# A change to a kernel

A Trainium2 kernel in raw Bass. Each change is traced through the code before it is run; then its result is given, and at the end why.

## The inputs

From the reference program:

~~~python
kernel_name = 'mk_seq_postln_d1_jaxref_r8_c23313'
_drawn_inputs = setup_inputs
def setup_inputs(seed: int=0):
    np.random.seed(seed)
    _w = jnp.asarray
    def _L0_attn_setup():
        import math
        import jax, jax.numpy as jnp
        import numpy as np
        B, C, D = (4, 256, 128)
        DQ = DV = 64
        H = 16
        key = jax.random.key(seed)
        kx, kq, kk, kv, kw = jax.random.split(key, 5)
        x = jax.random.normal(kx, (B, C, D), dtype=jnp.float32)
        Q = jax.random.normal(kq, (DQ, D, H), dtype=jnp.float32) / math.sqrt(D)
        K = jax.random.normal(kk, (DQ, D, H), dtype=jnp.float32) / math.sqrt(D)
        V = jax.random.normal(kv, (DV, D, H), dtype=jnp.float32) / math.sqrt(D)
        W = jax.random.normal(kw, (D, DV, H), dtype=jnp.float32) / math.sqrt(DV)
        return {'x': x, 'Q': Q, 'K': K, 'V': V, 'W': W}
    _L0_attn_in = _L0_attn_setup()
    def _L0_ffn_setup():
        import jax, jax.numpy as jnp
        import numpy as np
        B, T, C, H, E, K = (4, 128, 128, 512, 8, 2)
        key = jax.random.key(seed)
        ks = jax.random.split(key, 5)
        scale = 0.02
        return {'x': jax.random.normal(ks[0], (B, T, C), dtype=jnp.float32), 'Wg': jax.random.normal(ks[1], (C, E), dtype=jnp.float32) * scale, 'W1': jax.random.normal(ks[2], (E, C, H), dtype=jnp.float32) * scale, 'W3': jax.random.normal(ks[3], (E, C, H), dtype=jnp.float32) * scale, 'W2': jax.random.normal(ks[4], (E, H, C), dtype=jnp.float32) * scale}
    _L0_ffn_in = _L0_ffn_setup()
    _d = {'L0_attn_x': _L0_attn_in['x'], 'L0_attn_Q': _L0_attn_in['Q'], 'L0_attn_K': _L0_attn_in['K'], 'L0_attn_V': _L0_attn_in['V'], 'L0_attn_W': _L0_attn_in['W'], 'L0_ffn_Wg': _L0_ffn_in['Wg'], 'L0_ffn_W1': _L0_ffn_in['W1'], 'L0_ffn_W3': _L0_ffn_in['W3'], 'L0_ffn_W2': _L0_ffn_in['W2']}
    _x0 = _d['L0_attn_x']
    _d['L0_attn_x'] = jax.random.normal(jax.random.fold_in(jax.random.key(seed), 1), (32, 256, 128), dtype=_x0.dtype)
    del _x0
    return _d
def setup_inputs(seed=0):
    import zlib
    import numpy as np
    out = dict(_drawn_inputs(seed))
    spreads = {}
    factors = {'L0_attn_Q': 8.0,
     'L0_attn_K': 8.0,
     'L0_ffn_Wg': 7.786,
     'L0_ffn_W1': 6.866,
     'L0_ffn_W3': 6.826,
     'L0_ffn_W2': 6.834}
    for name, (base, spread) in spreads.items():
        noise = np.random.default_rng([zlib.crc32(name.encode()), seed]).standard_normal(out[name].shape)
        drawn = base * np.exp(spread * noise) if base else spread * noise
        out[name] = jnp.asarray(drawn.astype(out[name].dtype))
    for name, factor in factors.items():
        out[name] = (out[name] * factor).astype(out[name].dtype)
    return out
~~~

## The kernel

This version passes the check below. Parts that the changes do not touch are left out, as marked.

~~~python
from contextlib import ExitStack
import concourse.bass as bass
from concourse import mybir
F32 = mybir.dt.float32
F32R = mybir.dt.float32r
BF16 = mybir.dt.bfloat16
I32 = mybir.dt.int32
U32 = mybir.dt.uint32
ALU = mybir.AluOpType
ACT = mybir.ActivationFunctionType
AX = mybir.AxisListType
P = 128
BIG = 1.0e30
EPS = 1e-05
def wait_alone(eng, met, *waits):
    waits = [(s, c if isinstance(c, int) else eng.to_reg(c)) for s, c in waits]
    eng.wait_ge(met, 1)
    for s, c in waits:
        if not isinstance(c, int) or c > 0:
            eng.wait_ge(s, c)
def attention_phase(nc, ctx, keep, xT, x, wq, wk, wv, wz, wg, w1, w3, w2, x1_dram, slot_list):
    NB, C, D = x.shape
    N = NB * C
    E = wg.shape[1]
    F = w1.shape[2]
    GROUPS = 2 * (C // P) * 2
    H, HD = 16, 64
    NP = H // 2
    CHOOSE, ASSIGN, SCATTER = NP - 2, NP, NP
    U_LAG = 2
    UC = 8
    TC = C // P
    TRIPS = NB // 2
    SCALE = 1.0 / P
    RAW = 8
    REGION = N
    def sb(name, shape, dt=F32):
        return ctx.enter_context(nc.sbuf_tensor(name, shape, dt))
    def sem(name):
        return ctx.enter_context(nc.semaphore(name))
# ... lines 41 to 77 left out
    slot_f = sb("slot_f", [P, GROUPS])
    slot_u = sb("slot_u", [P, GROUPS], U32)
    entry = sb("entry", [P, GROUPS, 3], U32)
    entry_step = sb("entry_step", [P, GROUPS, 2], I32)
    blank = keep["w2"][:].rearrange("p e f -> p (e f)")[:, 0:slot_list.shape[0] // P * 3].bitcast(U32).rearrange("p (r w) -> p r w", w=3)
    region_i = sb("region_i", [P, E], I32)
    table = keep["table"]
    TILES = table.shape[2]
    region_f = sb("region_f", [P, E])
    used = sb("used", [P, E])
    used_i = sb("used_i", [P, E], I32)
    tiles_i = sb("tiles_i", [P, E], I32)
    tiles = sb("tiles", [P, E])
    upto = [sb(f"upto{i}", [P, E]) for i in range(2)]
    jump = sb("jump", [P, E])
    tile_i = sb("tile_i", [P, TILES], I32)
    tile_n = sb("tile_n", [P, TILES])
    past, past_j = (w_raw[:].rearrange("p a b -> p (a b)")[:, n * TILES * E:(n + 1) * TILES * E]
                    .rearrange("p (t e) -> p t e", e=E) for n in range(2))
    expert_f = sb("expert_f", [P, TILES])
    row_f = sb("row_f", [P, TILES])
    row_g = sb("row_g", [P, TILES])
    tri = sb("tri", [P, P], BF16)
    ones_b = sb("ones_b", [P, P], BF16)
    x1_cen = [sb(f"x1_cen{i}", [P, TC, D]) for i in range(2)]
    neghalf = sb("neghalf", [P, TC])
    eps = sb("eps", [P, TC])
    ident = keep["ident"]
    mask = sb("mask", [P, 2 * P])
    S = [ctx.enter_context(nc.psum_tensor(f"psS{i}", [P, 1024], F32)) for i in range(2)]
    T = ctx.enter_context(nc.psum_tensor("psT", [P, 512], F32))
    Z = [ctx.enter_context(nc.psum_tensor(f"psZ{i}", [P, 512], F32)) for i in range(2)]
    M = ctx.enter_context(nc.psum_tensor("psM", [P, 512], F32))
    WQK = [S[n // 2][:, n % 2 * 512:n % 2 * 512 + 512] for n in range(4)]
    WVZ = [T[:], Z[0][:], Z[1][:], M[:]]
    SCORES = [[(h * C, C), (2 * C + h * P, P)] for h in range(2)]
    BLOCKS = [[(2 * C + h * P, h * C, 0, 0), (h * C, h * C + P, 0, 1), (h * C + P, 2 * C + h * P, 1, 1)] for h in range(2)]
# ... lines 115 to 118 left out
    w_ready = sem("w_ready")
    consts = sem("consts")
    xt_landed = [sem(f"xt_landed{i}") for i in range(2)]
    xr_landed = [sem(f"xr_landed{i}") for i in range(2)]
# ... lines 123 to 148 left out
    lg_ready = sem("lg_ready")
    wg_landed = sem("wg_landed")
    route_step = sem("route_step")
    onehot_ready = sem("onehot_ready")
    gap_ready = sem("gap_ready")
    egap_ready = sem("egap_ready")
    prefix_done = sem("prefix_done")
    place_ready = sem("place_ready")
    entry_ready = sem("entry_ready")
    entry_next = sem("entry_next")
    table_step = sem("table_step")
    blank_ready = sem("blank_ready")
    lists_written = sem("lists_written")
    route_init = sem("route_init")
    f_landed = [sem(f"f_landed{i}") for i in range(RAW)]
    w2_landed = sem("w2_landed")
    f_hi_done = sem("f_hi_done")
    f_ready = sem("f_ready")
    x1_stored = [sem(f"x1_stored{i}") for i in range(2)]
    block = ctx.enter_context(nc.Block())
    def wait(eng, s, count):
        if not isinstance(count, int) or count > 0:
            eng.wait_ge(s, count)
    w_hi, w_lo, count = keep["w_hi"], keep["w_lo"], keep["count"]
    pieces = [(m, e) for m in range(2) for e in range(E)]
    def raw_piece(n):
        n %= RAW
        return w_raw[:, n // 2, (n % 2) * F:(n % 2 + 1) * F]
    class At:
        def __init__(self, i, k, first, last):
            self.i, self.k, self.first, self.last = i, k, first, last
            self.kb, self.hp = k // NP, k % NP
        def pair(self, off):
            return self.i * (2 * NP) + (self.k + off)
        def has(self, off):
            return (not self.first or self.k + off >= 0) and (not self.last or self.k + off < 2 * NP)
        def batch(self, off):
            return self.i * 2 + (self.kb + off)
        def has_batch(self, off):
            return (not self.first or self.kb + off >= 0) and (not self.last or self.kb + off < 2)
        def u_piece(self):
            off = 1 if self.hp >= U_LAG else 0
            if self.has_batch(off) and not (self.first and self.kb + off == 0):
                return off, (self.hp - U_LAG) % UC
            return None
        def has_route(self, hp):
            return self.k % (2 * NP) == hp and not (self.first and self.k < 2 * NP)
        def trip(self):
            return self.i + (self.k // (2 * NP) - 1)
        def hp_of(self, off):
            return (self.k + off) % NP
        def par(self, off):
            return (self.k + off) % 2
        def bpar(self, off):
            return (self.kb + off) % 2
    def trips(eng, step, tail):
        for k in range(2 * NP):
            step(At(0, k, True, False))
        with eng.Fori(1, TRIPS - 1) as i:
            for k in range(2 * NP):
                step(At(i, k, False, False))
        for k in range(2 * NP + tail):
            step(At(TRIPS - 1, k, False, True))
    DRAIN = 2 * NP
    @block.sync
    def _(sp):
        def load_xT(b, j):
            sp.dma_start(xT_raw[j][:], xT[bass.ds(b, 1)].rearrange("b p c -> p (b c)")).then_inc(xt_landed[j], 16)
        load_xT(0, 0)
        for dst, w in ((wk_raw, wk), (wq_raw, wq)):
            sp.dma_start(dst, w).then_inc(wqk_landed, 16)
        for dst, w in ((wv_raw, wv), (wz_raw, wz)):
            sp.dma_start(dst, w).then_inc(wvz_landed, 16)
        def load_x(b, j):
            sp.dma_start(x_res[j][:], x[bass.ds(b, 1)].rearrange("b (t p) d -> p (b t) d", p=P)).then_inc(xr_landed[j], 16)
        def step(at):
            if at.hp != 0:
                return
            if at.has_batch(2):
                wait(sp, xt_split, at.batch(1))
                load_xT(at.batch(2), at.bpar(2))
            if at.has_batch(-1):
                wait(sp, x1_ready, at.batch(0))
                sp.dma_start(x1_dram[bass.ds(at.batch(-1), 1)].rearrange("b (t p) d -> p (b t) d", p=P),
                             x1_cur[at.bpar(-1)][:]).then_inc(x1_stored[at.bpar(-1)], 16)
            if at.has_batch(1):
                wait(sp, r_ready, at.batch(0))
                load_x(at.batch(1), at.bpar(1))
        load_x(0, 0)
        load_xT(1, 1)
        sp.dma_start(wg_sb[:], wg).then_inc(wg_landed, 16)
        trips(sp, step, 1 + NP)
        for j in range(2):
            sp.wait_ge(x1_stored[j], 16 * TRIPS)
    @block.gpsimd
    def _(pool):
        nc.gpsimd.memset(ident[:], 0.0).then_inc(consts, 1)
        nc.gpsimd.memset(mask[:], 0.0).then_inc(consts, 1)
        nc.gpsimd.memset(tri[:], 1.0).then_inc(consts, 1)
        nc.gpsimd.memset(ones_b[:], 1.0).then_inc(consts, 1)
        nc.gpsimd.memset(neghalf[:], -0.5).then_inc(consts, 1)
        nc.gpsimd.memset(eps[:], EPS).then_inc(consts, 1)
        pool.wait_ge(consts, 6)
        nc.gpsimd.affine_select(out=ident[:], in_=ident[:], compare_op=ALU.not_equal, fill=1.0, base=0,
                                pattern=[[-1, P]], channel_multiplier=1).then_inc(consts, 1)
        nc.gpsimd.affine_select(out=mask[:, P:], in_=mask[:, P:], compare_op=ALU.is_ge, fill=BIG, base=0,
                                pattern=[[-1, P]], channel_multiplier=1).then_inc(consts, 1)
        nc.gpsimd.affine_select(out=tri[:], in_=tri[:], compare_op=ALU.is_gt, fill=0.0, base=0,
                                pattern=[[1, P]], channel_multiplier=-1).then_inc(consts, 1)
        rows = slot_list.shape[0] // P
        nc.gpsimd.memset(blank, 0).then_inc(blank_ready, 1)
        pool.wait_ge(blank_ready, 1)
        nc.gpsimd.iota(blank[:, :, 1], pattern=[[1, rows]], base=2 * N, channel_multiplier=rows).then_inc(blank_ready, 1)
        pool.wait_ge(blank_ready, 2)
        pool.dma_start(slot_list.rearrange("(p r) w -> p r w", r=rows), blank).then_inc(lists_written, 16)
        for w, choice in ((0, 0), (1, N)):
            nc.gpsimd.iota(entry[:, :, w].bitcast(I32), pattern=[[P, GROUPS // 2], [choice, 2]], base=-P * GROUPS // 2,
                           channel_multiplier=1).then_inc(route_init, 1)
        nc.gpsimd.iota(entry_step[:], pattern=[[0, GROUPS * 2]], base=P * GROUPS // 2, channel_multiplier=0).then_inc(route_init, 1)
        nc.gpsimd.iota(desc_i[:], pattern=[[0, GROUPS // 2], [-1, E]], base=E, channel_multiplier=0).then_inc(route_init, 1)
        nc.gpsimd.iota(region_i[:], pattern=[[REGION, E]], base=0, channel_multiplier=0).then_inc(route_init, 1)
        nc.gpsimd.iota(tile_i[:], pattern=[[1, TILES]], base=0, channel_multiplier=0).then_inc(route_init, 1)
        def load_piece(n):
            m, e = pieces[n]
            pool.dma_start(raw_piece(n), (w1, w3)[m][e]).then_inc(f_landed[n % RAW], 16)
        def split_piece(n):
            m, e = pieces[n]
            pool.wait_ge(f_hi_done, n + 1)
            nc.gpsimd.tensor_tensor(w_lo[m][:, e], raw_piece(n), w_hi[m][:, e].bitcast(F32), ALU.subtract).then_inc(f_ready, 1)
            if n + RAW < len(pieces):
                pool.wait_ge(f_ready, n + 1)
                load_piece(n + RAW)
        def written(t, g):
            return t * (GROUPS * 16) + (g + 1) * 16
        def advance(t):
            pool.wait_ge(lists_written, written(t, 0))
            places = entry[:, :, 0:2].bitcast(I32)
            nc.gpsimd.tensor_tensor(places, places, entry_step[:], ALU.add).then_inc(entry_next, 1)
        def scatter(t, g):
            wait_alone(pool, consts, (entry_ready, t + 1), (lists_written, written(t, g)))
            nc.gpsimd.indirect_dma_start(out=slot_list, out_offset=bass.IndirectOffsetOnAxis(ap=slot_u[:, g:g + 1], axis=0),
                                         in_=entry[:, g], in_offset=None).then_inc(lists_written, 16)
        def scale(at):
            n = at.pair(0)
            j = at.par(0)
            pool.wait_ge(rinv_done, n + 1)
            for c, (o, w) in enumerate(SCORES[0]):
                p = p_sb[j][:, o:o + 2 * w].rearrange("p (h k) -> p h k", h=2)
                last = nc.gpsimd.tensor_tensor(p, p, rinv[j][:, :, c:c + 1].to_broadcast([P, 2, w]), ALU.mult)
            last.then_inc(p_scaled, 1)
        def split(b, j, n_trip):
            pool.wait_ge(xt_landed[j], n_trip)
            wait(pool, scores_done, (b - 1) * NP)
            wait(pool, u_done, (b - 1) * UC)
            pool.wait_ge(xt_hi_done, b + 1)
            nc.gpsimd.tensor_tensor(xT_lo[j][:], xT_raw[j][:], xT_hi[j][:].bitcast(F32), ALU.subtract).then_inc(xt_split, 1)
        def step(at):
            if at.first and 2 * at.k < len(pieces):
                for n in (2 * at.k, 2 * at.k + 1):
                    split_piece(n)
            if at.has(0):
                scale(at)
            if at.has_route(CHOOSE):
                advance(at.trip())
            if at.k % (2 * NP) >= SCATTER and at.has_route(at.k % (2 * NP)):
                scatter(at.trip(), at.k % (2 * NP) - SCATTER)
            if at.hp == NP - 1 and at.has_batch(2):
                split(at.batch(2), at.bpar(2), (at.i + (at.kb + 2) // 2) * 16 + 16)
            if at.hp == 2 and at.has_batch(-1):
                j = at.bpar(-1)
                b = at.batch(-1)
                wait(pool, stats_done, b + 1)
                if not (at.first and at.kb < 3):
                    wait(pool, x1_stored[j], at.i * 16 + ((at.kb - 1) // 2) * 16)
                nc.gpsimd.tensor_tensor(veps[j][:], mv[j][:, :, 1], eps[:], ALU.add).then_inc(veps_done, 1)
                pool.wait_ge(veps_done, b + 1)
                nc.gpsimd.tensor_tensor(rstd[j][:], veps[j][:], neghalf[:], ALU.pow).then_inc(rstd_done, 1)
                pool.wait_ge(rstd_done, b + 1)
                nc.gpsimd.tensor_tensor(x1_cen[j][:], r_sb[j][:], mv[j][:, :, 0:1].to_broadcast([P, TC, D]),
                                        ALU.subtract).then_inc(cen_done, 1)
                pool.wait_ge(cen_done, b + 1)
                nc.gpsimd.tensor_tensor(x1_cur[j][:], x1_cen[j][:], rstd[j][:].unsqueeze(2).to_broadcast([P, TC, D]),
                                        ALU.mult).then_inc(x1_ready, 1)
        for n in range(RAW):
            load_piece(n)
        split(0, 0, 16)
        split(1, 1, 16)
        pool.wait_ge(lists_written, 16)
        for e in range(E):
            pool.dma_start(keep["w2"][:, e].rearrange("p (a c) -> p a c", c=D),
                           w2[e].rearrange("(a p) c -> p a c", p=P)).then_inc(w2_landed, 16)
        pool.wait_ge(w2_landed, 16 * E)
        trips(pool, step, DRAIN)
        pool.wait_ge(lists_written, written(TRIPS, 0))
    @block.scalar
    def _(act):
        def w_high(ready, products, hi, scale):
            act.wait_ge(ready, 1)
            for q, product in enumerate(products):
                nc.scalar.activation(hi[:, q * 512:q * 512 + 512], product, ACT.Copy, scale=scale).then_inc(w_hi_done, 1)
        def t_high(at, off):
            n = at.pair(off)
            act.wait_ge(t_done, n + 1)
            wait(act, scores_done, n - 1)
            nc.scalar.activation(t_hi[at.par(off)][:], T[:], ACT.Copy).then_inc(t_hi_done, 1)
        def xt_high(b, j, n_trip):
            act.wait_ge(xt_landed[j], n_trip)
            wait(act, scores_done, (b - 1) * NP)
            wait(act, u_done, (b - 1) * UC)
            nc.scalar.activation(xT_hi[j][:], xT_raw[j][:], ACT.Copy).then_inc(xt_hi_done, 1)
        def u_copy(b, j, c):
            act.wait_ge(u_done, b * UC + (c + 1))
            if c == 0:
                wait(act, z_step, (b - 1) * NP)
            t, quarter = c % 2, c // 2
            nc.scalar.activation(u_sb[j][:, t, quarter * 512:quarter * 512 + 512], M[:], ACT.Copy).then_inc(u_evac, 1)
        def step(at):
            if at.has(1):
                t_high(at, 1)
            if at.has(0):
                n = at.pair(0)
                j = at.par(0)
                wait(act, pT_done, n - 1)
                wait(act, rinv_done, n - 1)
                for c in range(2):
                    act.wait_ge(max_done, n * 4 + (c * 2 + 2))
                    for h in range(2):
                        o, w = SCORES[h][c]
                        nc.scalar.activation(p_sb[j][:, o:o + w], S[j][:, o:o + w], ACT.Exp, bias=nmax[j][:, h, c:c + 1],
                                             scale=-1.0, accum_out=rsum[j][:, h, c:c + 1]).then_inc(p_ready, 1)
            if at.first and 2 * at.k < len(pieces):
                for n in (2 * at.k, 2 * at.k + 1):
                    m, e = pieces[n]
                    act.wait_ge(f_landed[n % RAW], n // RAW * 16 + 16)
                    nc.scalar.activation(w_hi[m][:, e], raw_piece(n), ACT.Copy).then_inc(f_hi_done, 1)
            if at.hp == 4 and at.has_batch(-1):
                act.wait_ge(x1T_done, at.batch(0))
                wait(act, logits_done, at.batch(-1))
                nc.scalar.activation(x1T_sb[:], Z[at.bpar(-1)][:, 0:C], ACT.Copy).then_inc(x1T_evac, 1)
            if at.has_route(CHOOSE):
                act.wait_ge(gap_ready, at.trip() + 1)
                wait(act, entry_ready, at.trip())
                nc.scalar.activation(egap[:], gap[:], ACT.Exp).then_inc(egap_ready, 1)
            if at.hp == NP - 1 and at.has_batch(2):
                xt_high(at.batch(2), at.bpar(2), (at.i + (at.kb + 2) // 2) * 16 + 16)
            if at.u_piece():
                off, c = at.u_piece()
                u_copy(at.batch(off), at.bpar(off), c)
# ... lines 397 to 405 left out
    def _(dve):
        def w_low(products, hi, lo, scale, before):
            for q, product in enumerate(products):
                cols = slice(q * 512, q * 512 + 512)
                dve.wait_ge(w_hi_done, before + q + 1)
                nc.vector.scalar_tensor_tensor(out=lo[:, cols], in0=product, scalar=scale, in1=hi[:, cols].bitcast(F32),
                                               op0=ALU.mult, op1=ALU.subtract).then_inc(w_ready, 1)
        def t_low(at, off):
            j = at.par(off)
            dve.wait_ge(t_hi_done, at.pair(off + 1))
            nc.vector.tensor_tensor(t_lo[j][:], T[:], t_hi[j][:].bitcast(F32), ALU.subtract).then_inc(t_split, 1)
        w_low(WQK, wqk_hi, wqk_lo, -SCALE, 0)
        w_low(WVZ, wvz_hi, wvz_lo, 1.0 / H, 4)
        def step(at):
            if at.has(0):
                n = at.pair(0)
                j = at.par(0)
                wait_alone(dve, consts, (scores_done, n + 1), (p_ready, (n - 1) * 4))
                for c in range(2):
                    for h in range(2):
                        o, w = SCORES[h][c]
                        s_ap = S[j][:, o:o + w]
                        nc.vector.tensor_tensor_reduce(out=s_ap, in0=s_ap, in1=mask[:, 2 * P - w:], scale=1.0, scalar=3.0e38,
                                                       op0=ALU.add, op1=ALU.min, accum_out=nmax[j][:, h, c:c + 1]).then_inc(max_done, 1)
            if at.has(1):
                t_low(at, 1)
            if at.has(-1):
                n = at.pair(-1)
                j = at.par(-1)
                dve.wait_ge(pT_done, n + 1)
                wait(dve, z_step, n - 1)
                nc.vector.tensor_copy(pT_sb[j][:], S[j][:, 0:3 * C]).then_inc(pT_evac, 1)
            if at.has(0):
                n = at.pair(0)
                j = at.par(0)
                dve.wait_ge(p_ready, n * 4 + 4)
                wait(dve, p_scaled, n - 1)
                nc.vector.reciprocal(rinv[j][:], rsum[j][:]).then_inc(rinv_done, 1)
            if at.hp == 2 and at.has_batch(-1):
                b, j = at.batch(-1), at.bpar(-1)
                dve.wait_ge(z_step, at.batch(0) * NP)
                dve.wait_ge(xr_landed[j], (at.i + (at.kb - 1) // 2) * 16 + 16)
                wait(dve, x1_ready, b - 1)
                nc.vector.tensor_tensor(r_sb[j][:], Z[j][:, 0:TC * D].rearrange("p (t d) -> p t d", t=TC), x_res[j][:],
                                        ALU.add).then_inc(r_ready, 1)
                dve.wait_ge(r_ready, b + 1)
                for t in range(TC):
                    last = nc.vector.bn_stats(stats[j][:, t], r_sb[j][:, t])
                last.then_inc(bn_done, 1)
                wait_alone(dve, consts, (bn_done, b + 1))
                for t in range(TC):
                    last = nc.vector.bn_aggr(mv[j][:, t], stats[j][:, t])
                last.then_inc(stats_done, 1)
            if at.hp == 5 and at.has_batch(-1):
                jt = at.bpar(-1) * TC
                dve.wait_ge(logits_done, at.batch(0))
                nc.vector.tensor_copy(lg[:, jt:jt + TC], Z[at.bpar(-1)][:, 0:TC * E].rearrange("p (t e) -> p t e", e=E)).then_inc(lg_ready, 1)
            if at.has_route(CHOOSE):
                choose(at.trip())
            if at.has_route(ASSIGN):
                assign(at.trip(), Z[at.bpar(0)])
        T4 = GROUPS // 2
        STEPS = 16
        def choose(t):
            n = [0]
            def link(ins):
                n[0] += 1
                ins.then_inc(route_step, 1)
                dve.wait_ge(route_step, t * STEPS + n[0])
# ... lines 475 to 490 left out
        def assign(t, prefix):
            n = [11]
            def link(ins):
                n[0] += 1
                ins.then_inc(route_step, 1)
                dve.wait_ge(route_step, t * STEPS + n[0])
# ... lines 497 to 500 left out
            link(nc.vector.tensor_tensor(place[:], place[:], onehot[:].rearrange("p t c e -> p (t c) e"), ALU.mult))
            nc.vector.tensor_tensor(count[:], count[:], counts[:, GROUPS], ALU.add).then_inc(place_ready, 1)
            link(nc.vector.tensor_reduce(slot_f[:], place[:], AX.X, ALU.add))
            nc.vector.tensor_copy(slot_u[:], slot_f[:])
            dve.wait_ge(egap_ready, t + 1)
            link(nc.vector.tensor_scalar(egap1[:], egap[:], 1.0, None, ALU.add))
            w = entry[:].rearrange("p (t c) w -> p t c w", c=2)[:, :, :, 2].bitcast(F32)
            link(nc.vector.reciprocal(w[:, :, 0], egap1[:]))
            nc.vector.tensor_tensor(w[:, :, 1], w[:, :, 0], egap[:], ALU.mult).then_inc(entry_ready, 1)
            assert n[0] == STEPS
        def make_table():
            n = [0]
            def link(ins):
                n[0] += 1
                ins.then_inc(table_step, 1)
                dve.wait_ge(table_step, n[0])
            dve.wait_ge(place_ready, TRIPS)
            dve.wait_ge(f_ready, len(pieces))
            link(nc.vector.tensor_copy(region_f[:], region_i[:]))
            link(nc.vector.tensor_tensor(used[:], count[:], region_f[:], ALU.subtract))
            link(nc.vector.tensor_scalar(used_i[:], used[:], float(P - 1), None, ALU.add))
            link(nc.vector.tensor_scalar(tiles_i[:], used_i[:], P.bit_length() - 1, None, ALU.logical_shift_right))
            link(nc.vector.tensor_copy(tiles[:], tiles_i[:]))
            link(nc.vector.tensor_copy(upto[0][:], tiles[:]))
            for k, d in enumerate((1, 2, 4)):
                a, b = upto[k % 2], upto[(k + 1) % 2]
                nc.vector.tensor_copy(b[:, 0:d], a[:, 0:d])
                link(nc.vector.tensor_tensor(b[:, d:E], a[:, d:E], a[:, 0:E - d], ALU.add))
            total = upto[1]
            link(nc.vector.tensor_scalar(jump[:], tiles[:], -float(P), float(REGION), ALU.mult, ALU.add))
            link(nc.vector.tensor_copy(tile_n[:], tile_i[:]))
            link(nc.vector.tensor_tensor(past[:], tile_n[:].unsqueeze(2).to_broadcast([P, TILES, E]),
                                         total[:].unsqueeze(1).to_broadcast([P, TILES, E]), ALU.is_ge))
            nc.vector.tensor_reduce(expert_f[:], past[:], AX.X, ALU.add)
            link(nc.vector.tensor_tensor(past_j[:], past[:], jump[:].unsqueeze(1).to_broadcast([P, TILES, E]), ALU.mult))
            link(nc.vector.tensor_reduce(row_f[:], past_j[:], AX.X, ALU.add))
            link(nc.vector.scalar_tensor_tensor(out=row_g[:], in0=tile_n[:], scalar=float(P), in1=row_f[:], op0=ALU.mult, op1=ALU.add))
            nc.vector.tensor_scalar(table[:, 0], row_g[:], float(E * REGION), None, ALU.min)
            nc.vector.tensor_scalar(table[:, 1], expert_f[:], float(E - 1), None, ALU.min)
        dve.wait_ge(route_init, 6)
        nc.vector.tensor_copy(desc[:], desc_i[:]).then_inc(route_init, 1)
        nc.vector.tensor_copy(count[:], region_i[:]).then_inc(route_init, 1)
        dve.wait_ge(route_init, 8)
        t_low(At(0, 0, True, False), 0)
        trips(dve, step, DRAIN)
        make_table()
    @block.tensor
    def _(pe):
        def project(at, off):
            n = at.pair(off)
            cols = slice(at.hp_of(off) * P, at.hp_of(off) * P + P)
            b_off = (at.k + off) // NP - at.kb
            if at.hp_of(off) == 0:
# ... lines 554 to 556 left out
            for h in range(2):
                out = T[:, h * C:h * C + C]
                cols = slice((2 * at.hp_of(off) + h) * D, (2 * at.hp_of(off) + h + 1) * D)
                nc.tensor.matmul(out, wqk_hi[:, cols], xT_hi[j][:], start=True, stop=False)
                nc.tensor.matmul(out, wqk_hi[:, cols], xT_lo[j][:], start=False, stop=False)
# ... lines 562 to 603 left out
        def u_chunk(b, j, c):
# ... lines 605 to 610 left out
            nc.tensor.matmul(M[:], xT_lo[j][:, rows], wvz_hi[:, cols], start=False, stop=False)
            nc.tensor.matmul(M[:], xT_hi[j][:, rows], wvz_lo[:, cols], start=False, stop=True).then_inc(u_done, 1)
        def step(at):
            if at.has(0):
                scores(at)
            if at.has(1):
                project(at, 1)
            b, hp = at.batch(0), at.hp
            aux = Z[at.bpar(-1)]
            if hp == 4 and at.has_batch(-1):
                pe.wait_ge(x1_ready, b)
                j = at.bpar(-1)
                for t in range(TC):
                    last = nc.tensor.transpose(aux[:, t * P:t * P + P], x1_cur[j][:, t], ident[:])
                last.then_inc(x1T_done, 1)
            if hp == 5 and at.has_batch(-1):
                pe.wait_ge(x1T_evac, b)
                for t in range(TC):
                    last = nc.tensor.matmul(aux[:, t * E:t * E + E], x1T_sb[:, t * P:t * P + P], wg_sb[:], start=True, stop=True)
                last.then_inc(logits_done, 1)
            if at.has_route(ASSIGN):
                pe.wait_ge(onehot_ready, at.trip() + 1)
                aux = Z[at.bpar(0)]
                oh = onehot_b[:].rearrange("p t c e -> p (t c) e")
                nc.tensor.matmul(aux[:, 0:GROUPS * E], tri[:], oh.rearrange("p g e -> p (g e)"), start=True, stop=False,
                                 skip_group_check=True)
                for g in range(GROUPS):
                    last = nc.tensor.matmul(aux[:, (g + 1) * E:(GROUPS + 1) * E].rearrange("p (g e) -> p g e", e=E), ones_b[:],
                                            oh[:, g:g + 1].to_broadcast([P, GROUPS - g, E]), start=False,
                                            stop=(g == GROUPS - 1), skip_group_check=True)
                last.then_inc(prefix_done, 1)
            if at.has(-1):
                transpose_p(at, -1)
            if at.has(-2):
                values(at, -2)
            if at.u_piece():
                off, c = at.u_piece()
                u_chunk(at.batch(off), at.bpar(off), c)
        pe.wait_ge(consts, 9)
        for landed, done, products, left, right in ((wqk_landed, wqk_done, WQK, wk_raw, wq_raw),
                                                    (wvz_landed, wvz_done, WVZ, wv_raw, wz_raw)):
# ... lines 652 to 661 left out
def experts_phase(nc, ctx, keep, x1, slot_list, y, x1_all):
# ... lines 663 to 665 left out
    table, ident = keep["table"], keep["ident"]
    E, F = w1_hi.shape[1:]
    N = x1.shape[0] * x1.shape[1]
    D = x1.shape[2]
    A = F // P
    REGION = N
    RING = 8
    LAG = 5
    TILES = table.shape[2]
    TRIP = 2 * RING
    TRIPS = (TILES + RING) // TRIP
    assert TRIPS * TRIP == TILES + RING
    def sb(name, shape, dt=F32):
        return ctx.enter_context(nc.sbuf_tensor(name, shape, dt))
    def ps(name):
        return ctx.enter_context(nc.psum_tensor(name, [P, 512], F32))
    def sem(name):
        return ctx.enter_context(nc.semaphore(name))
    entry = [sb(f"slots{i}", [P, 3], U32) for i in range(RING)]
    xg = [sb(f"xg{i}", [P, D]) for i in range(RING)]
    xg_hi = [sb(f"xg_hi{i}", [P, P], F32R) for i in range(RING)]
    xg_lo = [sb(f"xg_lo{i}", [P, P], F32R) for i in range(RING)]
    gate = [sb(f"gate{i}", [P, F]) for i in range(2)]
    hid = [sb(f"hid{i}", [P, F]) for i in range(2)]
    hidT_sb = [sb(f"hidT_sb{i}", [P, F]) for i in range(2)]
    y_sb = [sb(f"y_sb{i}", [P, D]) for i in range(RING)]
    H1 = [ps(f"psH1{i}") for i in range(2)]
    H3 = [ps(f"psH3{i}") for i in range(2)]
    XT, HT, YO = ps("psXT"), ps("psHT"), ps("psYO")
    one = sb("one", [P, 1])
    one_silu = sb("one_silu", [P, 1])
    consts = sem("consts2")
    silu_loaded = sem("silu_loaded")
    x1_landed = sem("x1_landed")
    slots_landed = [sem(f"slots_landed{i}") for i in range(RING)]
    x_gathered = [sem(f"x_gathered{i}") for i in range(RING)]
    xT_done = sem("xT_done")
    xT_hi_done = sem("xT_hi_done")
    xT_split = sem("xT_split")
    up_done = sem("up_done")
    gate_done = sem("gate_done")
    hid_ready = sem("hid_ready")
    hidT_done = sem("hidT_done")
    hidT_evac = sem("hidT_evac")
    down_done = sem("down_done")
    y_ready = sem("y_ready")
    y_stored = sem("y_stored")
    block = ctx.enter_context(nc.Block())
    def wait(eng, s, value):
        if not isinstance(value, int) or value > 0:
            eng.wait_ge(s, value)
    class At:
        def __init__(self, i, k, first, last):
            self.i, self.k, self.first, self.last = i, k, first, last
        def tile(self, off):
            return self.i * TRIP + (self.k + off - RING)
        def has(self, off):
            return (not self.first or self.k + off >= RING) and (not self.last or self.k + off < TRIP)
        def ring(self, off, n=RING):
            return (self.k + off) % n
        def use(self, off):
            return self.i * 2 + ((self.k + off) // RING - 1)
    def trips(eng, step, tail=RING):
        for k in range(RING, TRIP):
            step(At(0, k, True, False))
        for k in range(TRIP):
            step(At(1, k, False, False))
        with eng.Fori(2, TRIPS - 1) as i:
            for k in range(TRIP):
                step(At(i, k, False, False))
        for k in range(TRIP + tail):
            step(At(TRIPS - 1, k, False, True))
    @block.sync
    def _(sp):
        def load_slots(at, off):
            r = at.ring(off)
            wait(sp, y_stored, (at.tile(off) - RING + 1) * 16)
            row = sp.value_load(table[0:1, 0, bass.ds(at.tile(off), 1)], min_val=0, max_val=E * REGION)
            sp.dma_start(entry[r][:], slot_list[bass.ds(row, P)]).then_inc(slots_landed[r], 16)
        trips(sp, lambda at: at.has(0) and load_slots(at, 0), 0)
        x1_tiles = x1.rearrange("b (t p) d -> p (b t) d", p=P)
        quarter = N // P // 4
        for n in range(4):
            part = slice(n * quarter, (n + 1) * quarter)
            sp.dma_start(x1_all[:, part], x1_tiles[:, part]).then_inc(x1_landed, 16)
        sp.wait_ge(x1_landed, 16 * 4)
    @block.gpsimd
    def _(pool):
        nc.gpsimd.memset(one[:], 1.0).then_inc(consts, 1)
        pool.wait_ge(consts, 1)
        def step(at):
            if at.has(-LAG):
                r = at.ring(-LAG)
                wait_alone(pool, consts, (y_ready, at.tile(1 - LAG)), (y_stored, at.tile(-LAG) * 16))
                nc.gpsimd.indirect_dma_start(out=y, out_offset=bass.IndirectOffsetOnAxis(ap=entry[r][:, 1:2], axis=0),
                                             in_=y_sb[r][:], in_offset=None).then_inc(y_stored, 16)
            if at.has(0):
                r = at.ring(0)
                wait_alone(pool, consts, (slots_landed[r], at.use(0) * 16 + 16), (xT_done, at.tile(0) - RING + 1))
                nc.gpsimd.indirect_dma_start(out=xg[r][:], out_offset=None, in_=x1.rearrange("b c d -> (b c) d"),
                                             in_offset=bass.IndirectOffsetOnAxis(ap=entry[r][:, 0:1], axis=0)
                                             ).then_inc(x_gathered[r], 16)
        trips(pool, step)
        pool.wait_ge(y_stored, TILES * 16)
    @block.scalar
    def _(act):
        def x_high(at, off):
            act.wait_ge(xT_done, at.tile(off + 1))
            wait(act, up_done, at.tile(off) - RING + 1)
            nc.scalar.activation(xg_hi[at.ring(off)][:], XT[:, 0:P], ACT.Copy).then_inc(xT_hi_done, 1)
        def step(at):
            if at.has(1):
                x_high(at, 1)
            if at.has(0):
                j = at.ring(0, 2)
                act.wait_ge(up_done, at.tile(1))
                wait(act, hid_ready, at.tile(-1))
                nc.scalar.activation(gate[j][:], H1[j][:], ACT.Silu).then_inc(gate_done, 1)
            if at.has(-2):
                act.wait_ge(down_done, at.tile(-1))
                wait(act, y_stored, (at.tile(-2) - RING + 1) * 16)
                r = at.ring(-2)
                nc.scalar.activation(y_sb[r][:], YO[:, 0:D], ACT.Copy, scale=entry[r][:, 2:3].bitcast(F32)).then_inc(y_ready, 1)
            if at.has(-1):
                j = at.ring(-1, 2)
                act.wait_ge(hidT_done, at.tile(0))
                wait(act, down_done, at.tile(-2))
                nc.scalar.activation(hidT_sb[j][:], HT[:], ACT.Copy).then_inc(hidT_evac, 1)
        act.wait_ge(consts, 1)
        nc.scalar.activation(one_silu[:], one[:], ACT.Silu).then_inc(silu_loaded, 1)
        x_high(At(0, RING, True, False), 0)
        trips(act, step)
    @block.vector
    def _(dve):
        def x_low(at, off):
            r = at.ring(off)
            dve.wait_ge(xT_hi_done, at.tile(off + 1))
            nc.vector.tensor_tensor(xg_lo[r][:], XT[:, 0:P], xg_hi[r][:].bitcast(F32), ALU.subtract).then_inc(xT_split, 1)
        def step(at):
            if at.has(1):
                x_low(at, 1)
            if at.has(0):
                j = at.ring(0, 2)
                dve.wait_ge(gate_done, at.tile(1))
                wait(dve, hidT_done, at.tile(-1))
                nc.vector.tensor_tensor(hid[j][:], H3[j][:], gate[j][:], ALU.mult).then_inc(hid_ready, 1)
        x_low(At(0, RING, True, False), 0)
        trips(dve, step)
    @block.tensor
    def _(pe):
        def transpose_x(at, off):
            r = at.ring(off)
            pe.wait_ge(x_gathered[r], at.use(off) * 16 + 16)
            wait(pe, xT_split, at.tile(off))
            nc.tensor.transpose(XT[:, 0:P], xg[r][:], ident[:]).then_inc(xT_done, 1)
        def expert(at, off):
            return pe.value_load(table[0:1, 1, bass.ds(at.tile(off), 1)], min_val=0, max_val=E - 1)
        def up(at, e):
            j, r = at.ring(0, 2), at.ring(0)
            e = bass.ds(e, 1)
            pe.wait_ge(xT_split, at.tile(1))
            wait(pe, hid_ready, at.tile(-1))
            for out, hi, lo in ((H1[j], w1_hi, w1_lo), (H3[j], w3_hi, w3_lo)):
                w_h, w_l = (w[:, e].rearrange("p e f -> p (e f)") for w in (hi, lo))
                nc.tensor.matmul(out[:], xg_hi[r][:], w_h, start=True, stop=False)
                nc.tensor.matmul(out[:], xg_lo[r][:], w_h, start=False, stop=False)
                last = nc.tensor.matmul(out[:], xg_hi[r][:], w_l, start=False, stop=True)
            last.then_inc(up_done, 1)
        def transpose_hid(at, off):
            j = at.ring(off, 2)
            pe.wait_ge(hid_ready, at.tile(off + 1))
            wait(pe, hidT_evac, at.tile(off))
            for a in range(A):
                last = nc.tensor.transpose(HT[:, a * P:a * P + P], hid[j][:, a * P:a * P + P], ident[:])
            last.then_inc(hidT_done, 1)
        def down(at, off, e):
            j = at.ring(off, 2)
            e = bass.ds(e, 1)
            pe.wait_ge(hidT_evac, at.tile(off + 1))
            wait(pe, y_ready, at.tile(off))
            w = w2[:, e].rearrange("p e f -> p (e f)")
            for a in range(A):
                last = nc.tensor.matmul(YO[:, 0:D], hidT_sb[j][:, a * P:a * P + P], w[:, a * D:a * D + D],
                                        start=(a == 0), stop=(a == A - 1))
            last.then_inc(down_done, 1)
        experts = {}
        def step(at):
            if at.k == 0:
                experts.clear()
                for off in (-2, -1):
                    if at.has(off):
                        experts[off] = expert(at, off)
            if at.has(0):
                experts[at.k] = expert(at, 0)
                up(at, experts[at.k])
            if at.has(1):
                transpose_x(at, 1)
            if at.has(-2):
                down(at, -2, experts[at.k - 2])
            if at.has(-1):
                transpose_hid(at, -1)
        transpose_x(At(0, RING, True, False), 0)
        trips(pe, step)
def finish_phase(nc, ctx, x1_all, y, out):
    NB, C, D = out.shape
    N = NB * C
    TB = 4
    STEPS = N // (P * TB)
    def sb(name, shape, dt=F32):
        return ctx.enter_context(nc.sbuf_tensor(name, shape, dt))
    def sem(name):
        return ctx.enter_context(nc.semaphore(name))
    R = 4
# ... lines 879 to 890 left out
    consts = sem("consts3")
# ... lines 892 to 901 left out
    block = ctx.enter_context(nc.Block())
    def rows(a, n):
        return a[n * P * TB:(n + 1) * P * TB].rearrange("(t p) d -> p t d", p=P)
    of = out.rearrange("b c d -> (b c) d")
    @block.sync
    def _(sp):
        for n in range(STEPS):
            r = n % R
            if n >= R:
                sp.wait_ge(sum2, n - R + 1)
            sp.dma_start(ya[r][:], rows(y, n)).then_inc(landed[r], 16)
            sp.dma_start(yb[r][:], rows(y[N:2 * N], n)).then_inc(landed[r], 16)
    @block.vector
    def _(dve):
        def shift(n):
            r = n % R
            dve.wait_ge(rs_done, n + 1)
            nc.vector.scalar_tensor_tensor(out=nm[r][:], in0=mv[r][:, :, 0], scalar=-1.0, in1=rs[r][:], op0=ALU.mult,
                                           op1=ALU.mult).then_inc(nm_done, 1)
        for n in range(STEPS):
            r = n % R
            dve.wait_ge(sum1, n + 1)
            if n >= R:
                dve.wait_ge(o_ready, n - R + 1)
            nc.vector.tensor_tensor(s2[r][:], s1[r][:], yb[r][:], ALU.add).then_inc(sum2, 1)
            dve.wait_ge(sum2, n + 1)
            for t in range(TB):
                last = nc.vector.bn_stats(st[r][:, t], s2[r][:, t])
            last.then_inc(st_done, 1)
            dve.wait_ge(st_done, n + 1)
            for t in range(TB):
                last = nc.vector.bn_aggr(mv[r][:, t], st[r][:, t])
            last.then_inc(mv_done, 1)
            if n:
                shift(n - 1)
        shift(STEPS - 1)
    @block.gpsimd
    def _(pool):
        nc.gpsimd.memset(neghalf[:], -0.5).then_inc(consts, 1)
        nc.gpsimd.memset(eps[:], EPS).then_inc(consts, 1)
        pool.wait_ge(consts, 2)
        def first_sum(n):
            r = n % R
            pool.wait_ge(landed[r], n // R * 32 + 32)
            if n >= R:
                pool.wait_ge(sum2, n - R + 1)
            nc.gpsimd.tensor_tensor(s1[r][:], x1_all[:, n * TB:(n + 1) * TB], ya[r][:], ALU.add).then_inc(sum1, 1)
        first_sum(0)
        for n in range(STEPS):
            r = n % R
            if n + 1 < STEPS:
                first_sum(n + 1)
            pool.wait_ge(mv_done, n + 1)
            nc.gpsimd.tensor_tensor(ve[r][:], mv[r][:, :, 1], eps[:], ALU.add).then_inc(ve_done, 1)
            pool.wait_ge(ve_done, n + 1)
            nc.gpsimd.tensor_tensor(rs[r][:], ve[r][:], neghalf[:], ALU.pow).then_inc(rs_done, 1)
    @block.scalar
    def _(act):
        for n in range(STEPS):
            r = n % R
            act.wait_ge(nm_done, n + 1)
            if n >= R:
                act.wait_ge(stored[r], n // R * 16)
            for t in range(TB):
                last = nc.scalar.activation(o[r][:, t], s2[r][:, t], ACT.Identity, bias=nm[r][:, t:t + 1], scale=rs[r][:, t:t + 1])
            last.then_inc(o_ready, 1)
            act.wait_ge(o_ready, n + 1)
            act.dma_start(rows(of, n), o[r][:]).then_inc(stored[r], 16)
        for r in range(R):
            act.wait_ge(stored[r], (STEPS - 1 - r) // R * 16 + 16)
def program(nc, xT, x, wq, wk, wv, wz, wg, w1, w3, w2, out):
    NB, C, D = x.shape
    N = NB * C
    E, _, F = w1.shape
    x1 = nc.dram_tensor("x1", [NB, C, D], F32).ap()
    slot_list = nc.dram_tensor("slot_list", [E * N + P, 3], U32).ap()
    y = nc.dram_tensor("y", [2 * N + E * N + P, D], F32).ap()
    with ExitStack() as ctx:
        def sb(name, shape, dt=F32):
            return ctx.enter_context(nc.sbuf_tensor(name, shape, dt))
        keep = {
            "w_hi": [sb(f"f{n}_hi", [P, E, F], F32R) for n in range(2)],
            "w_lo": [sb(f"f{n}_lo", [P, E, F], F32R) for n in range(2)],
            "w2": sb("f2", [P, E, F]),
            "count": sb("count", [P, E]),
            "ident": sb("ident", [P, P]),
            "table": sb("table", [P, 2, 2 * N // P + E], I32),
        }
        with ExitStack() as inner:
            attention_phase(nc, inner, keep, xT, x, wq, wk, wv, wz, wg, w1, w3, w2, x1, slot_list)
        x1_all = sb("x1_all", [P, N // P, D])
        with ExitStack() as inner:
            experts_phase(nc, inner, keep, x1, slot_list, y, x1_all)
        with ExitStack() as inner:
            finish_phase(nc, inner, x1_all, y, out)
def kernel(**inputs):
# ... lines 998 to 1016 left out
    for name, a in lay.items():
        a = _np.ascontiguousarray(a)
        arrays[f"in_{name}"] = a
        args.append(nc.dram_tensor(f"in_{name}", a.shape, _mybir.dt.from_np(a.dtype), kind="ExternalInput").ap())
    out = nc.dram_tensor("out_0", x.shape, _mybir.dt.float32, kind="ExternalOutput").ap()
# ... lines 1022 to 1025 left out
~~~

## The check

Each version is built for the chip and then run in the instruction-level simulator with its race detector on. The run must end, and the outputs must be finite and agree with the reference within bounds. A version can fail by a data race, a semaphore race, a deadlock, NaN or inf, wrong values, a read of memory that it has not written, or a refusal by the build. The simulator fills memory that was never written with NaN and refuses most reads of bytes that still belong to an earlier tile.

## Change 1, to the kernel above

~~~diff
--- before.py
+++ after.py
@@ -158,7 +158,7 @@
     entry_next = sem("entry_next")
     table_step = sem("table_step")
     blank_ready = sem("blank_ready")
-    lists_written = sem("lists_written")
+    lists_written = [sem(f"lists_written{g}") for g in range(GROUPS)]
     route_init = sem("route_init")
     f_landed = [sem(f"f_landed{i}") for i in range(RAW)]
     w2_landed = sem("w2_landed")
@@ -260,7 +260,9 @@
         pool.wait_ge(blank_ready, 1)
         nc.gpsimd.iota(blank[:, :, 1], pattern=[[1, rows]], base=2 * N, channel_multiplier=rows).then_inc(blank_ready, 1)
         pool.wait_ge(blank_ready, 2)
-        pool.dma_start(slot_list.rearrange("(p r) w -> p r w", r=rows), blank).then_inc(lists_written, 16)
+        for g in range(GROUPS):
+            part = slice(g * rows // GROUPS, (g + 1) * rows // GROUPS)
+            pool.dma_start(slot_list.rearrange("(p r) w -> p r w", r=rows)[:, part], blank[:, part]).then_inc(lists_written[g], 16)
         for w, choice in ((0, 0), (1, N)):
             nc.gpsimd.iota(entry[:, :, w].bitcast(I32), pattern=[[P, GROUPS // 2], [choice, 2]], base=-P * GROUPS // 2,
                            channel_multiplier=1).then_inc(route_init, 1)
@@ -278,16 +280,15 @@
             if n + RAW < len(pieces):
                 pool.wait_ge(f_ready, n + 1)
                 load_piece(n + RAW)
-        def written(t, g):
-            return t * (GROUPS * 16) + (g + 1) * 16
         def advance(t):
-            pool.wait_ge(lists_written, written(t, 0))
+            for g in range(GROUPS):
+                pool.wait_ge(lists_written[g], t * 16 + 16)
             places = entry[:, :, 0:2].bitcast(I32)
             nc.gpsimd.tensor_tensor(places, places, entry_step[:], ALU.add).then_inc(entry_next, 1)
         def scatter(t, g):
-            wait_alone(pool, consts, (entry_ready, t + 1), (lists_written, written(t, g)))
+            wait_alone(pool, consts, (entry_ready, t + 1))
             nc.gpsimd.indirect_dma_start(out=slot_list, out_offset=bass.IndirectOffsetOnAxis(ap=slot_u[:, g:g + 1], axis=0),
-                                         in_=entry[:, g], in_offset=None).then_inc(lists_written, 16)
+                                         in_=entry[:, g], in_offset=None).then_inc(lists_written[g], 16)
         def scale(at):
             n = at.pair(0)
             j = at.par(0)
@@ -333,13 +334,15 @@
             load_piece(n)
         split(0, 0, 16)
         split(1, 1, 16)
-        pool.wait_ge(lists_written, 16)
+        for g in range(GROUPS):
+            pool.wait_ge(lists_written[g], 16)
         for e in range(E):
             pool.dma_start(keep["w2"][:, e].rearrange("p (a c) -> p a c", c=D),
                            w2[e].rearrange("(a p) c -> p a c", p=P)).then_inc(w2_landed, 16)
         pool.wait_ge(w2_landed, 16 * E)
         trips(pool, step, DRAIN)
-        pool.wait_ge(lists_written, written(TRIPS, 0))
+        for g in range(GROUPS):
+            pool.wait_ge(lists_written[g], TRIPS * 16 + 16)
     @block.scalar
     def _(act):
         def w_high(ready, products, hi, scale):
@@ -709,7 +712,7 @@
     hidT_evac = sem("hidT_evac")
     down_done = sem("down_done")
     y_ready = sem("y_ready")
-    y_stored = sem("y_stored")
+    y_stored = [sem(f"y_stored{i}") for i in range(RING)]
     block = ctx.enter_context(nc.Block())
     def wait(eng, s, value):
         if not isinstance(value, int) or value > 0:
@@ -739,7 +742,7 @@
     def _(sp):
         def load_slots(at, off):
             r = at.ring(off)
-            wait(sp, y_stored, (at.tile(off) - RING + 1) * 16)
+            wait(sp, y_stored[r], at.use(off) * 16)
             row = sp.value_load(table[0:1, 0, bass.ds(at.tile(off), 1)], min_val=0, max_val=E * REGION)
             sp.dma_start(entry[r][:], slot_list[bass.ds(row, P)]).then_inc(slots_landed[r], 16)
         trips(sp, lambda at: at.has(0) and load_slots(at, 0), 0)
@@ -756,9 +759,9 @@
         def step(at):
             if at.has(-LAG):
                 r = at.ring(-LAG)
-                wait_alone(pool, consts, (y_ready, at.tile(1 - LAG)), (y_stored, at.tile(-LAG) * 16))
+                wait_alone(pool, consts, (y_ready, at.tile(1 - LAG)))
                 nc.gpsimd.indirect_dma_start(out=y, out_offset=bass.IndirectOffsetOnAxis(ap=entry[r][:, 1:2], axis=0),
-                                             in_=y_sb[r][:], in_offset=None).then_inc(y_stored, 16)
+                                             in_=y_sb[r][:], in_offset=None).then_inc(y_stored[r], 16)
             if at.has(0):
                 r = at.ring(0)
                 wait_alone(pool, consts, (slots_landed[r], at.use(0) * 16 + 16), (xT_done, at.tile(0) - RING + 1))
@@ -766,7 +769,8 @@
                                              in_offset=bass.IndirectOffsetOnAxis(ap=entry[r][:, 0:1], axis=0)
                                              ).then_inc(x_gathered[r], 16)
         trips(pool, step)
-        pool.wait_ge(y_stored, TILES * 16)
+        for r in range(RING):
+            pool.wait_ge(y_stored[r], TILES // RING * 16)
     @block.scalar
     def _(act):
         def x_high(at, off):
@@ -783,8 +787,8 @@
                 nc.scalar.activation(gate[j][:], H1[j][:], ACT.Silu).then_inc(gate_done, 1)
             if at.has(-2):
                 act.wait_ge(down_done, at.tile(-1))
-                wait(act, y_stored, (at.tile(-2) - RING + 1) * 16)
                 r = at.ring(-2)
+                wait(act, y_stored[r], at.use(-2) * 16)
                 nc.scalar.activation(y_sb[r][:], YO[:, 0:D], ACT.Copy, scale=entry[r][:, 2:3].bitcast(F32)).then_inc(y_ready, 1)
             if at.has(-1):
                 j = at.ring(-1, 2)
~~~

### Trace

1. Hunks in the diff's order.
 - `lists_written` becomes eight semaphores (GROUPS = 2*(256//128)*2 = 8).
 - The blanking DMA of `slot_list` becomes eight column parts, part g counting on `lists_written[g]`.
 - `written` goes. `advance` waits on all eight. `scatter(t, g)` loses its wait on earlier scatters and counts on its own semaphore.
 - Before the trips and after them, single waits become loops of eight.
 - `y_stored` becomes eight semaphores, one per ring slot.
 - `load_slots` waits `y_stored[r]` for `at.use(off) * 16`. The `y` scatter loses `(y_stored, at.tile(-LAG) * 16)`.
 - The end wait of `pool` is `TILES // RING * 16` per slot. The copy to `y_sb[r]` waits `y_stored[r]` for `at.use(-2) * 16`, after `r` is set.

2. Blank parts. N = 32*256 = 8192, so `slot_list` has 8*8192 + 128 = 65664 rows and `rows` = 513. The parts are 0:64, 64:128, 128:192, 192:256, 256:320, 320:384, 384:448, 448:513. They are disjoint and cover 513. `blank` takes 1539 of the 4096 words of a `w2` partition. Its writers finish before `pool.wait_ge(blank_ready, 2)`. The bytes are reused by the `w2` loads only after `pool.wait_ge(lists_written[g], 16)` for each g, so all eight reads are complete. This closes.

3. Counts of `lists_written[g]`. After blanking each holds 16. `advance(0)` waits 16 on each, already met. Trip 0 scatters once per g, giving 32; `advance(1)` waits 1*16 + 16 = 32. A middle trip, t = 7: waits 128, that is the blank plus seven scatters. TRIPS = 16, so the end waits 272 = 16 + 16*16. Between two increments of one semaphore lies an `advance` that waits for the former, so no wait can be met by a mix of two DMAs on one semaphore. That is the discipline the Trainium skill's DMA page asks for: one semaphore per in-flight slot.

4. Do scatters of one trip overlap on `slot_list`? Scatters g and g+1 run at consecutive k (8 to 15 of the trip) with only `(entry_ready, t + 1)` before each. The second can be issued while the first is in flight. Their rows come from `slot_u`, whose deciding lines in `assign` are partly left out. `prefix_done`, `tri` and `count` indicate a running rank per expert, which would give every assignment its own row. By that reading the bytes differ; whether the checker takes the real rows or the whole tensor for an indirect write is not printed. This stays an open risk, with a surer test in the `y` scatters.

5. Reuse of `entry` and `slot_u`. `advance(t)` rewrites `entry` words 0 and 1 only after all scatters of t-1 are complete. `assign` writes `slot_u` on the Vector engine; the wait that ties it to `entry_next` would be in its left-out lines. The printed `act` line waits `entry_ready`, which does not settle it. No change is made to that chain's increment, and `entry_next` still implies all eight completions.

6. Counts of `y_stored[r]`. TILES = 2*8192//128 + 8 = 136, TRIPS = (136+8)/16 = 9. `tile` = 16i + k + off - 8, and `use` = 2i + (k+off)//8 - 1, which equals tile//8; `ring` equals tile % 8. Tile 0 (i = 0, k = 8): use 0, no wait. Tile 8 (i = 1, k = 0): use 1, waits 16 on slot 0, met by tile 0's scatter. For i = 4, k = 0, off = -2: tile 54, use 8 + (-1) - 1 = 6, slot 6; 54 = 6*8 + 6. Last, tile 135: use 16, slot 7, waits 256. The end wait is 17*16 = 272 for 17 uses. All agree.

7. Are `y_sb[r]` and `entry[r]` protected? The ACT copy of tile n waits for the scatter of tile n-8 in the same slot, the last reader of `y_sb[r]`. `load_slots` likewise waits for that scatter before replacing `entry[r]`. The removed chain is not needed for these buffers. Could the waits deadlock? Tile n needs only tile n-8's scatter, issued at step n-3, so no cycle appears.

8. What else did the removed wait `(y_stored, at.tile(-LAG) * 16)` order? It held scatter n until scatters 0..n-1 had landed in `y`. Now scatter n waits only `y_ready` at n+1. Scatter n-1 may still be writing. The DMA page of the Trainium skill states that DMAs through the same queue are not ordered in their writes, and only the completion semaphore orders them. The question becomes whether two neighbouring tiles name the same rows of `y`.

9. Rows of filled tiles. Word 1 of a real entry starts from `[choice, 2]` with choice N, so it is a token plus 0 or N, unique. An unfilled slot keeps `iota(blank[:, :, 1], ..., base=2 * N, channel_multiplier=rows)`, that is 16384 + slot row, unique per list row. So tiles with different list rows do not collide.

10. Rows of surplus tiles. `make_table` sets `jump` = REGION - 128*tiles and `row_g` = 128*tile + the jumps of passed experts. Once all eight are passed, `row_g` = 128*tile + 65536 - 128*total, at least 65536, and `nc.vector.tensor_scalar(table[:, 0], row_g[:], float(E * REGION), None, ALU.min)` clamps it to 65536. Every surplus tile therefore loads list rows 65536..65663, whose word 1 is 81920..82047. All surplus tiles scatter to the same 128 rows of `y`.

11. How many surplus tiles are there? The counts sum to 16384 = 128*128. The padding over eight experts is a whole number of tiles from 0 to 7, so total is 128 to 135 and surplus is 8 down to 1. Only a padding of exactly seven tiles leaves one; with ordinary remainders about four are left, say tiles 132, 133, 134, 135, in slots 4, 5, 6, 7.

12. Following 132 and 133. Scatter 132 counts on `y_stored[4]`, scatter 133 on `y_stored[5]`. Before scatter 133, `pool` waits `y_ready` 134. The ACT copy of 133 waits `down_done` and `y_stored[5]` for tile 125. `load_slots` of 133 waits for tile 125 too. Nobody waits `y_stored[4]` for tile 132 until the end loop. Two writes to rows 81920..82047 are thus unordered. The values are never read, since `finish_phase` loads `rows(y, n)` and `rows(y[N:2 * N], n)` within 0..16383, so output values would survive; the conflict is in the access order.

13. Weighing. Counts, slot reuse and blank parts hold, and no output value is at risk. The expected first fault is a write-write conflict in DRAM between unordered indirect DMAs: on `y` for the surplus tiles, and earlier on `slot_list` if indirect writes are judged by the whole tensor. The doubt is whether the detector follows indirect destinations or takes one queue as ordered. The forecast is a data race.

Verdict before the run: it fails with a data race (chance of passing: 24 in 100).

### Result

The version failed with a data race.

~~~text
RaceCondition: Single-core race (core 0)
WRITE(y) without proper synchronization with prior op WRITE(y) that updates y_stored5 to 272, but this WRITE only waited on y_stored5 >= 256. Both are SDMA packets (numbered per (queue, engine) ring, over the whole run, in the order their producers registered them): prior is packet #429 on SWDGE queue 0 (qPoolDynamic) engine 0; current is packet #430 on SWDGE queue 0 (qPoolDynamic) engine 0: same ring (engine 0), but no packet from #429 up to (not including) #430 carries DMB or WB, and a bit on the later packet itself orders nothing before it. Remedy: DMB or WB on the earlier packet (or one be [cut]
Prior Instruction I-6223 :  PL DMACopy out=[dt.float32@y_set:[[128, 82048], [1, 128]]] in=[dt.float32@y_sb5_set:[[128, 128], [1, 128]], dt.uint32@slots5_set+1:[[3, 128], [1, 1]], R[Pool_last_index_6221]] queue=qPoolDynamic mode=Copy oob_is_err=True cce_op=AluOpType.bypass single_packet=False ant_dge_precooked=False  update:S[y_stored5]+=16
Current Instruction I-6228 :  PL DMACopy out=[dt.float32@y_set:[[128, 82048], [1, 128]]] in=[dt.float32@y_sb6_set:[[128, 128], [1, 128]], dt.uint32@slots6_set+1:[[3, 128], [1, 1]], R[Pool_last_index_6226]] queue=qPoolDynamic mode=Copy oob_is_err=True cce_op=AluOpType.bypass single_packet=False ant_dge_precooked=False  update:S[y_stored6]+=16
~~~

## Trying a fix

Steps 10 to 12 found this fault. The message has tile 133 (`y_sb5`, raising `y_stored5` to 272) against tile 134 (`y_sb6`), with only `y_stored5 >= 256` waited. The repair must order neighbouring scatters wherever both tiles can be surplus.

~~~diff
--- before.py
+++ after.py
@@ -760,5 +760,8 @@
             if at.has(-LAG):
                 r = at.ring(-LAG)
-                wait_alone(pool, consts, (y_ready, at.tile(1 - LAG)))
+                waits = [(y_ready, at.tile(1 - LAG))]
+                if at.last and at.tile(-LAG) > 2 * N // P:
+                    waits.append((y_stored[at.ring(-LAG - 1)], at.use(-LAG - 1) * 16 + 16))
+                wait_alone(pool, consts, *waits)
                 nc.gpsimd.indirect_dma_start(out=y, out_offset=bass.IndirectOffsetOnAxis(ap=entry[r][:, 1:2], axis=0),
                                              in_=y_sb[r][:], in_offset=None).then_inc(y_stored[r], 16)
~~~

Tiles 129 to 135 now each wait for the preceding scatter: slots 0 to 6 at 16*16 + 16 = 272, their final counts, so the writes form a chain. Surplus starts at tile 128 at the earliest, and all these tiles lie in the last trip, where `at.tile` is an integer. The awaited scatter is always issued earlier, so no cycle arises. Earlier tiles keep overlapping on distinct rows. The remaining risk is another race that this one hid. Chance of passing: 90 in 100.

The patched version passed the check.

The run confirms that order among the surplus scatters is enough; not run on a chip. The patch cures the fault but adds more order than this run's data needs: with surplus likely from 133, the waits before scatters 129 to 133 part distinct rows. The number of surplus tiles is known only at run time and can be eight, so a test fixed at build time has to cover these scatters too. It gives up overlap for tiles 128 to 135. "The repair must order" is too strong: distinct surplus rows, by lifting the `ALU.min` clamp on `table[:, 0]`, raising `max_val` in `load_slots` and enlarging `slot_list` and `y`, should also do.

## Why change 1 failed

The deciding rule, from the DMA page of the Trainium skill, is that two DMA writes through one queue are not ordered; for a kernel author the completion semaphore orders them.

Before the change, `(y_stored, at.tile(-LAG) * 16)` held each `y` scatter until all earlier ones had landed.

On a chip the disputed rows would hold either tile's data. `finish_phase` loads only rows 0 to 16383 of `y`, so the code shows no harm to the output: only the checker objects (not run on a chip).

The trace in hindsight. Step 10 decided it, with step 12 tracing the missing wait; its 65536 and 81920..82047 agree with the code. Step 11's "say tiles 132, 133, 134, 135" was a guess; the message's pair suggests 133 to 135.

Step 13's doubts close: the detector likely follows real indirect rows, since no earlier scatter was flagged, and it does not take two writes through one queue as ordered. The unchained `slot_list` scatters of step 4 also stand in the patched version, so they are no second fault under this check. Steps 4 and 5 rested on left-out lines of `assign`.

To carry over. When a chain of waits between indirect DMA writes is split into per-slot semaphores, check the destination rows of every pair of slots, padding and clamped surplus tiles included, because the old chain may have been the only order between writes to shared dummy rows.
